# A change to a kernel

A Trainium2 kernel in raw Bass. Each change is traced through the code before it is run; then its result is given, and at the end why.

## The inputs

From the reference program:

~~~python
kernel_name = 'mk_flamingo_gated_d2_seqx_r2_8e8914'
~~~

The reference program's inputs, by name, type and shape:

~~~text
x: float32 [2, 2048, 512]
ctx_1024: float32 [2, 154, 512]
mask_Bx1xSxS2_ik1: int32 [2, 1, 2048, 154]
g_xattn: float32 [2]
g_ffn: float32 [2]
L0_xattn_wq: float32 [512, 512]
L0_xattn_wk: float32 [512, 512]
L0_xattn_wv: float32 [512, 512]
L0_xattn_wo: float32 [512, 512]
L0_xattn_bq: float32 [512]
L0_xattn_bk: float32 [512]
L0_xattn_bv: float32 [512]
L0_xattn_bo: float32 [512]
L0_ffn_gate_w: float32 [512, 64]
L0_ffn_shared_gate_w: float32 [512, 1]
L0_ffn_shared_gate_up_w: float32 [512, 2048]
L0_ffn_shared_down_w: float32 [1024, 512]
L0_ffn_expert_gate_up_w: float32 [64, 512, 512]
L0_ffn_expert_down_w: float32 [64, 256, 512]
L1_xattn_wq: float32 [512, 512]
L1_xattn_wk: float32 [512, 512]
L1_xattn_wv: float32 [512, 512]
L1_ffn_W_Q: float32 [512, 512]
L1_ffn_W_K: float32 [512, 512]
L1_ffn_W_O: float32 [512, 512]
L1_ffn_W_inv: float32 [512, 512]
L1_ffn_V_fwd: float32 [8, 512, 64]
L1_ffn_W_fwd: float32 [8, 512, 64]
L1_ffn_U_fwd: float32 [8, 512, 64]
L1_ffn_b_fwd: float32 [8, 512]
L1_ffn_V_inv: float32 [8, 512, 64]
L1_ffn_W_inv_exp: float32 [8, 512, 64]
L1_ffn_U_inv: float32 [8, 512, 64]
L1_ffn_b_inv: float32 [8, 512]
L1_ffn_router_w1: float32 [512, 512]
L1_ffn_router_b1: float32 [512]
L1_ffn_router_w2: float32 [8, 512]
L1_ffn_router_b2: float32 [8]
L1_ffn_alpha_bi: float32 []
L1_ffn_expert_bias: float32 [8]
~~~

## The kernel

This version passes the check below. Parts that the changes do not touch are left out, as marked.

~~~python
from contextlib import ExitStack
import concourse.bass as bass
from concourse import mybir
F32, F16, BF16 = mybir.dt.float32, mybir.dt.float16, mybir.dt.bfloat16
U32 = mybir.dt.uint32
ALU, ACT = mybir.AluOpType, mybir.ActivationFunctionType
AX = mybir.AxisListType
P = 128
D = 512
KT = D // P
BATCH, SEQ, CTX = 2, 2048, 154
T = BATCH * SEQ
BLK = 512
TPB = BLK // P
NBB = SEQ // BLK
HEADS, HD = 16, 32
HH = HEADS // 2
REM = CTX - P
HG = P // HD
E, TOPK, CAP = 64, 8, 256
SLOTS = E * CAP
EI = 256
IS = 1024
FB = IS // P
RH, KE, RR = 512, 8, 64
KR = KE * RR
WS = 256.0
EPS = 1e-5
BIG = 65536.0
EPL = 16
class Engine:
    def __init__(self, eng, sem):
        self.eng, self.sem, self.n = eng, sem, 0
    def mark(self, ins):
        ins.then_inc(self.sem, 1)
        self.n += 1
        return (self.sem, self.n)
    def need(self, *tokens):
        for sem, value in tokens:
            self.eng.wait_ge(sem, value)
class Port:
    def __init__(self, sem):
        self.sem, self.n = sem, 0
    def mark(self, ins):
        ins.then_inc(self.sem, 16)
        self.n += 16
        return (self.sem, self.n)
class SoftPort:
    def __init__(self, sem, per_turn):
        self.sem, self.per_turn, self.n, self.base = sem, per_turn, 0, 0
    def turn(self, g):
        self.base = g * self.per_turn
    def mark(self, ins):
        ins.then_inc(self.sem, 16)
        self.n += 16
        return (self.sem, self.base + self.n)
class Ring:
    def __init__(self, bufs):
        self.bufs = bufs
        self.reset()
    def reset(self):
        self.free, self.was, self.at = [()] * len(self.bufs), [()] * len(self.bufs), 0
    def take(self):
        i = self.at % len(self.bufs)
        self.at += 1
        free = self.free[i]
        assert free is not None, "taken before its last user gave it back"
        self.was[i], self.free[i] = free, None
        return self.bufs[i], i, free
    def give(self, i, *tokens):
        self.free[i] = tokens
class Core:
    def __init__(self, nc, ctx):
        self.nc, self.ctx = nc, ctx
        self.sems, self.ports, self.soft = [], [], []
        self.engines = []
        for name, engine in (("tensor", nc.tensor), ("scalar", nc.scalar), ("vector", nc.vector),
                             ("gpsimd", nc.gpsimd), ("sync", nc.sync)):
            sem = ctx.enter_context(nc.semaphore(f"s_{name}"))
            self.engines.append(Engine(engine, sem))
            self.sems.append(sem)
        self.pe, self.act, self.vec, self.pool, self.sp = self.engines
        self.idle = ctx.enter_context(nc.sbuf_tensor("idle", [P, 2], F32))
        nc.gpsimd.memset(self.idle[:, :], 0.0)
    def port(self, name):
        sem = self.ctx.enter_context(self.nc.semaphore(name))
        self.sems.append(sem)
        self.ports.append(Port(sem))
        return self.ports[-1]
    def soft_port(self, name, per_turn):
        self.soft.append(SoftPort(self.ctx.enter_context(self.nc.semaphore(name)), per_turn))
        return self.soft[-1]
    def meet(self):
        for p in self.ports:
            if p.n:
                self.sp.need((p.sem, p.n))
        for p in self.soft:
            if p.n:
                assert p.n == p.per_turn
                self.pool.need((p.sem, p.base + p.n))
        if any(p.n for p in self.soft):
            self.nc.gpsimd.tensor_tensor(self.idle[:, 0:1], self.idle[:, 1:2], self.idle[:, 1:2], ALU.add)
        self.nc.all_engine_barrier()
        for sem in self.sems:
            self.nc.sync.sem_clear(sem)
        self.nc.all_engine_barrier()
        for e in self.engines:
            e.n = 0
        for p in self.ports + self.soft:
            p.n = 0
def split3(c, out, lhs, rhs, ks, start=True, stop=True):
    n = len(ks)
    for i, k in enumerate(ks):
        for j, (a, b) in enumerate(((0, 0), (0, 1), (1, 0))):
            mm = c.nc.tensor.matmul(out, lhs(a, k), rhs(b, k), start=start and i == 0 and j == 0,
                                    stop=stop and i == n - 1 and j == 2)
    return mm
def load_split(c, stage, port, dst, src, after=()):
    c.sp.need(*after)
    got = port.mark(c.nc.sync.dma_start(stage, src))
    c.act.need(got)
    hi = c.act.mark(c.nc.scalar.activation(dst(0), stage, ACT.Copy, scale=WS))
    c.vec.need(hi, got)
    return (c.vec.mark(c.nc.vector.scalar_tensor_tensor(dst(1), stage, WS, dst(0), ALU.mult, ALU.subtract)),)
class NormBuffers:
    def __init__(self, c, ctx, tag, banks, turned=2, nx=3):
        nc = c.nc
        sb = lambda n, s, d: ctx.enter_context(nc.sbuf_tensor(f"{tag}_{n}", s, d))
# ... lines 129 to 138 left out
    def reset(self):
        for r in (self.x, self.z, self.zs, self.zT):
            r.reset()
def load_tokens(c, nb, src, row):
    x, i, free = nb.x.take()
    c.sp.need(*free)
    got = nb.px[i].mark(c.nc.sync.dma_start(
        x[:, :, :], src[bass.ds(row, BLK), :].rearrange("(t p) d -> p t d", p=P)))
    return x, i, got
def statistics(c, K, nb, w):
    nc, x = c.nc, w["x"]
# ... lines 150 to 155 left out
    c.act.need(tok)
    sd = c.act.mark(nc.scalar.activation(nb.sd[:, :], nb.mv[:, :, 1], ACT.Sqrt, bias=K.eps[:, 0:1]))
    c.vec.need(sd)
    w["rstd"] = c.vec.mark(nc.vector.reciprocal(nb.rstd[:, :], nb.sd[:, :]))
    w["zT"], w["zi"], w["zT_free"] = nb.zT.take()
    w["turned"] = []
def halves(c, nb, w, t, low):
    nc = c.nc
    z, i, free = nb.z.take()
    c.vec.need(w["rstd"], *free)
    w["x_done"] = c.vec.mark(nc.vector.tensor_scalar(z[:, :], w["x"][:, t, :], nb.mv[:, t, 0:1],
                                                     nb.rstd[:, t:t + 1], ALU.subtract, ALU.mult))
    zs, j, free = nb.zs.take()
    c.act.need(w["x_done"], *free)
    hi = c.act.mark(nc.scalar.copy(zs[:, 0, :], z[:, :]))
    low.need(hi)
    lo = low.mark(low.eng.tensor_tensor(zs[:, 1, :], z[:, :], zs[:, 0, :], ALU.subtract))
    nb.z.give(i, lo)
    w["zs", t] = (zs, j, lo)
# ... lines 175 to 177 left out
    bank, bi, free = nb.banks.take()
# ... lines 179 to 191 left out
def place(h):
    return (h % HG) * (HH // HG) + h // HG
class Consts:
    pass
def constants(c, ctx, I):
    nc, K = c.nc, Consts()
    sb = lambda n, s, d: ctx.enter_context(nc.sbuf_tensor(n, s, d))
    K.id32, K.id16, K.eps = sb("id32", [P, P], F32), sb("id16", [P, P], F16), sb("eps", [P, 1], F32)
    K.gates, K.tg, K.tgw = sb("gates", [P, 4], F32), sb("tg", [P, 4], F32), sb("tgw", [P, 4], F32)
    pg = c.port("gates_in")
    tok = c.pool.mark(nc.gpsimd.memset(K.id32[:, :], 0.0))
    c.pool.need(tok)
    tok = c.pool.mark(nc.gpsimd.affine_select(out=K.id32[:, :], in_=K.id32[:, :], compare_op=ALU.not_equal,
                                              fill=1.0, base=0, pattern=[[-1, P]], channel_multiplier=1))
    c.vec.need(tok)
    c.vec.mark(nc.vector.tensor_copy(K.id16[:, :], K.id32[:, :]))
    c.vec.mark(nc.vector.memset(K.eps[:, :], EPS))
    for i, g in enumerate((I["g_xattn"], I["g_ffn"])):
        got = pg.mark(nc.sync.dma_start(K.gates[:, 2 * i:2 * i + 2],
                                        g.rearrange("(a n) -> a n", a=1).broadcast_to([P, 2])))
        c.sp.need(got)
    c.act.need(got)
    tok = c.act.mark(nc.scalar.activation(K.tg[:, :], K.gates[:, :], ACT.Tanh))
    c.vec.need(tok)
    c.vec.mark(nc.vector.tensor_scalar(K.tgw[:, :], K.tg[:, :], 1.0 / WS, None, ALU.mult))
    c.meet()
    return K
def attention(c, K, I, layer, src, dst, R=None, oute=None):
    nc = c.nc
    L0 = layer == 0
    with ExitStack() as ctx:
        sb = lambda n, s, d: ctx.enter_context(nc.sbuf_tensor(f"at{layer}_{n}", s, d))
        port = lambda n: c.port(f"at{layer}_{n}")
        gen = Ring([ctx.enter_context(nc.psum_tensor(f"at{layer}_g{i}", [P, 512], F32)) for i in range(2)])
        trp = Ring([ctx.enter_context(nc.psum_tensor(f"at{layer}_t{i}", [P, 512], F32)) for i in range(2)])
        S = ctx.enter_context(nc.psum_tensor(f"at{layer}_S", [P, HH, 256], F32))
        nrm = NormBuffers(c, ctx, f"at{layer}", gen, turned=1, nx=4 if L0 else 3)
        wq = sb("wq", [P, 2, KT, D], F16)
        wk, wv = sb("wk", [P, KT, D], F32), sb("wv", [P, KT, D], F32)
        kctx = sb("kctx", [P, KT, CTX], F32)
        rctx = sb("rctx", [P, KT, P], F32)
        KTn = sb("KT", [P, KT, CTX], F32)
        V = sb("V", [P, HEADS, P], F32)
        VR = sb("VR", [P, KT, P], F32)
        qT = Ring([sb(f"qT{i}", [P, KT, BLK], F32) for i in range(2)])
        s = Ring([sb(f"s{i}", [P, HH, CTX], F32) for i in range(3)])
        prob = Ring([sb(f"p{i}", [P, HH * (P + HD)], F32) for i in range(2)])
        pT = Ring([sb(f"pT{i}", [P, HH + 2, BLK], F32) for i in range(2)])
        mx, sm, rs = (Ring([sb(f"{n}{i}", [P, HH], F32) for i in range(3)]) for n in ("mx", "sm", "rs"))
        pw, pk, pv, pc, pr = (port(n) for n in ("wq", "wk", "wv", "kctx", "rctx"))
        pst = [port(f"st{i}") for i in range(len(nrm.x.bufs))]
# ... lines 243 to 246 left out
        pv.mark(nc.sync.dma_start(wv[:, :, :], wv_d))
        if L0:
            wo = sb("wo", [P, 2, KT, D], F16)
            oT = Ring([sb(f"oT{i}", [P, 2, KT, BLK], F16) for i in range(1)])
            bq, bqs, bk = sb("bq", [P, KT], F32), sb("bqs", [P, KT], F32), sb("bk", [P, KT], F32)
            bv, bo, tbo = sb("bv", [P, D], F32), sb("bo", [P, D], F32), sb("tbo", [P, D], F32)
            limi = [sb(f"mi{i}", [P, TPB, CTX], mybir.dt.int32) for i in range(1)]
            lim = Ring([sb(f"lim{i}", [P, TPB, CTX], F32) for i in range(2)])
            pb, pm = port("bias"), port("mask")
            stage1 = qT.bufs[1]
            load_split(c, stage1[:, :, :], port("wo"), lambda h: wo[:, h, :, :],
# ... lines 258 to 261 left out
            for dstb, n in ((bv, "bv"), (bo, "bo")):
                got = pb.mark(nc.sync.dma_start(dstb[:, :], I[f"L0_xattn_{n}"].rearrange("(a n) -> a n", a=1)
                                                .broadcast_to([P, D])))
            c.vec.need(got)
            c.vec.mark(nc.vector.tensor_scalar(bqs[:, :], bq[:, :], HD ** -0.5, None, ALU.mult))
            c.vec.mark(nc.vector.tensor_scalar(tbo[:, :], bo[:, :], K.tg[:, 0:1], None, ALU.mult))
        else:
            oF = Ring([sb(f"oF{i}", [P, KT, BLK], F32) for i in range(1)])
        c.vec.mark(nc.vector.memset(V[:, :, :], 0.0))
        c.vec.mark(nc.vector.memset(VR[:, :, :], 0.0))
        for b in prob.bufs:
            c.pool.mark(nc.gpsimd.memset(b[:, :], 0.0))
        if not L0:
            rb = ReturnBuffers(c, ctx)
        c.meet()
        with nc.Fori(0, BATCH) as g:
            for r in (gen, trp, qT, s, prob, pT, mx, sm, rs, *((oT, lim) if L0 else (oF,))):
                r.reset()
            nrm.reset()
            if not L0:
                rb.turn(g)
            gotc = pc.mark(nc.sync.dma_start(kctx[:, :, :], I["ctxT"][bass.ds(g, 1), :, :]
# ... lines 284 to 287 left out
            def load(b):
                row = g * SEQ + b * BLK
                x, xi, got = load_tokens(c, nrm, src, row)
                w = blocks[b] = dict(x=x, xi=xi, got=got, row=row, tile=g * (SEQ // P) + b * TPB)
                if L0:
                    c.sp.need(*mask_free[0])
                    w["mask"] = pm.mark(nc.sync.dma_start(limi[0][:, :, :], I["mask"][bass.ds(row, BLK), :]
                                                          .rearrange("(t p) n -> p t n", p=P)))
            mask_free = [()]
            def limits(b):
                l, li, free = lim.take()
                c.vec.need(blocks[b]["mask"], *free)
                a = c.vec.mark(nc.vector.tensor_scalar(l[:, :, :], limi[0][:, :, :], 0.0, None, ALU.not_equal))
                mask_free[0] = (a,)
                c.vec.need(a)
                a = c.vec.mark(nc.vector.tensor_scalar(l[:, :, :], l[:, :, :], 1e30, -1e30, ALU.mult, ALU.add))
                c.vec.need(a)
                a = c.vec.mark(nc.vector.tensor_scalar(l[:, :, :], l[:, :, :], 100.0, None, ALU.add))
                blocks[b]["m"] = (l, li, a)
            def gather_returns_begin(b):
                begin_returns(c, R, rb, blocks[b])
            def gather_returns(b, t):
                gather_tile(c, rb, oute, blocks[b], t)
            def add_returns(b, t):
                add_tile(c, rb, blocks[b], t)
            def stats(b):
                statistics(c, K, nrm, blocks[b])
            def turn_z(b, t):
                turn_tile(c, K, nrm, blocks[b], t)
            def prepare(b, t):
                w = blocks[b]
                halves(c, nrm, w, t, c.vec)
                w["x_ready"] = w["x_done"]
                if L0:
                    c.pool.need(w["x_done"])
                    w["x_ready"] = c.pool.mark(nc.gpsimd.tensor_tensor(w["x"][:, t, :], w["x"][:, t, :],
                                                                       tbo[:, :], ALU.add))
            def project(b, m):
                w = blocks[b]
                if m == 0:
                    w["q"], w["qi"], free = qT.take()
                    c.act.need(*free)
                    c.pe.need(*w["turned"])
                bank, bi, free = gen.take()
                c.pe.need(*free)
                mm = split3(c, bank[:, :], lambda h, k: wq[:, h, k, m * P:(m + 1) * P],
                            lambda h, k: w["zT"][:, h, k, :], range(KT))
                tok = c.pe.mark(mm)
                c.act.need(tok)
                sc = HD ** -0.5 / WS
                if L0:
                    out = c.act.mark(nc.scalar.activation(w["q"][:, m, :], bank[:, :], ACT.Identity,
                                                          bias=bqs[:, m:m + 1], scale=sc))
                else:
                    out = c.act.mark(nc.scalar.activation(w["q"][:, m, :], bank[:, :], ACT.Copy, scale=sc))
                gen.give(bi, out)
                w["q_ready"] = out
                if m == KT - 1:
                    nrm.zT.give(w["zi"], tok)
            score_free = [()]
            def scores(b, u, t):
                w = blocks[b]
                c.pe.need(w["q_ready"], *score_free[0])
                for h in range(HH):
                    o, m = HD * (h % HG), 2 * u + h // HG
                    mm = nc.tensor.matmul(S[:, place(h), 0:CTX], w["q"][o:o + HD, m, t * P:(t + 1) * P],
                                          KTn[o:o + HD, m, :], start=True, stop=True)
                tok = c.pe.mark(mm)
                if (u, t) == (1, TPB - 1):
                    qT.give(w["qi"], tok)
                sb_, si, free = s.take()
                c.vec.need(*free)
                mxb, mi, free = mx.take()
                c.vec.need(*free)
                smb, smi, free = sm.take()
                c.vec.need(*free)
                rsb, ri, free = rs.take()
                c.vec.need(*free)
                c.vec.need(tok)
                if L0:
                    l, li, lt = w["m"]
                    c.vec.need(lt)
                    a = c.vec.mark(nc.vector.scalar_tensor_tensor(
                        sb_[:, :, :], S[:, :, 0:CTX], -100.0,
                        l[:, t:t + 1, :].broadcast_to([P, HH, CTX]), ALU.max, ALU.min))
                    score_free[0] = (a,)
                    if (u, t) == (1, TPB - 1):
                        lim.give(li, a)
                    c.vec.need(a)
                    top = c.vec.mark(nc.vector.tensor_reduce(mxb[:, :], sb_[:, :, :], AX.X, ALU.max))
                    c.pool.need(top)
                    sub = c.pool.mark(nc.gpsimd.tensor_tensor(
                        sb_[:, :, :], sb_[:, :, :], mxb[:, :, None].broadcast_to([P, HH, CTX]), ALU.subtract))
                else:
                    top = c.vec.mark(nc.vector.tensor_reduce(mxb[:, :], S[:, :, 0:CTX], AX.X, ALU.max))
                    c.vec.need(top)
                    sub = c.vec.mark(nc.vector.tensor_tensor(
                        sb_[:, :, :], S[:, :, 0:CTX], mxb[:, :, None].broadcast_to([P, HH, CTX]), ALU.subtract))
                    score_free[0] = (sub,)
                mx.give(mi, sub)
                return dict(b=b, u=u, t=t, s=sb_, si=si, sm=smb, smi=smi, rs=rsb, ri=ri, sub=sub)
            def exponentials(v):
                c.act.need(v["sub"])
                v["ex"] = c.act.mark(nc.scalar.activation(v["s"][:, :, :], v["s"][:, :, :], ACT.Exp))
            def probabilities(v):
                sb_, smb, rsb = v["s"], v["sm"], v["rs"]
                pb_, v["pi"], free = prob.take()
                c.pool.need(*free)
                v["p"] = pb_
                c.vec.need(v["ex"])
                a = c.vec.mark(nc.vector.tensor_reduce(smb[:, :], sb_[:, :, :], AX.X, ALU.add))
                c.vec.need(a)
                r = c.vec.mark(nc.vector.reciprocal(rsb[:, :], smb[:, :]))
                sm.give(v["smi"], r)
                c.pool.need(r)
                main = pb_[:, 0:HH * P].rearrange("p (h n) -> p h n", h=HH)
                rem = pb_[:, HH * P:].rearrange("p (j r n) -> p r j n", r=HG, n=HD)
                srem = sb_[:, :, P:CTX].rearrange("p (r j) n -> p r j n", r=HG)
                rrem = rsb[:, :].rearrange("p (r j) -> p r j", r=HG)[:, :, :, None]
                nc.gpsimd.tensor_tensor(main, sb_[:, :, 0:P], rsb[:, :, None].broadcast_to([P, HH, P]), ALU.mult)
                tok = c.pool.mark(nc.gpsimd.tensor_tensor(rem[:, :, :, 0:REM], srem,
                                                          rrem.broadcast_to([P, HG, HH // HG, REM]), ALU.mult))
                s.give(v["si"], tok)
                rs.give(v["ri"], tok)
                v["p_ready"] = tok
            def turn(v):
                w, u, t = blocks[v["b"]], v["u"], v["t"]
                if t == 0:
                    w["pT", u] = (*pT.take(), [])
                ptb, _, pT_free, outs = w["pT", u]
                c.pe.need(v["p_ready"])
                for j0 in range(0, HH + 2, 4):
                    n = min(4, HH + 2 - j0)
                    bank, bi, free = trp.take()
                    c.pe.need(*free)
                    for j in range(n):
                        mm = nc.tensor.transpose(bank[:, j * P:(j + 1) * P],
                                                 v["p"][:, (j0 + j) * P:(j0 + j + 1) * P], K.id32[:, :])
                    tok = c.pe.mark(mm)
                    e = c.vec if j0 == 8 else c.act
                    e.need(tok, *pT_free)
                    dst_ = ptb[:, j0:j0 + n, t * P:(t + 1) * P]
                    srcb = bank[:, 0:n * P].rearrange("p (j n) -> p j n", j=n)
                    out = e.mark(nc.vector.tensor_copy(dst_, srcb) if j0 == 8 else nc.scalar.copy(dst_, srcb))
                    trp.give(bi, out)
                    outs.append(out)
                prob.give(v["pi"], tok)
            def values(b, u, gi):
                w = blocks[b]
                ptb, pti, _, ready = w["pT", u]
                c.pe.need(*ready)
                if (u, gi) == (0, 0):
                    w["o"], w["oi"], free = (oT if L0 else oF).take()
                    c.act.need(*free)
                    c.vec.need(*(oT if L0 else oF).was[w["oi"]])
                    w["o_ready"] = []
                grp = 2 * u + gi
                bank, bi, free = gen.take()
                c.pe.need(*free)
                for j in range(HG):
                    nc.tensor.matmul(bank[:, :], V[:, grp * HG + j, :],
                                     ptb[:, place(gi * HG + j), :],
                                     start=(j == 0), stop=False)
                tok = c.pe.mark(nc.tensor.matmul(bank[:, :], VR[:, grp, :], ptb[:, HH + gi, :],
                                                 start=False, stop=True))
                c.act.need(tok)
                if L0:
                    hi = c.act.mark(nc.scalar.copy(w["o"][:, 0, grp, :], bank[:, :]))
                    c.vec.need(hi)
                    out = c.vec.mark(nc.vector.tensor_tensor(w["o"][:, 1, grp, :], bank[:, :],
                                                             w["o"][:, 0, grp, :], ALU.subtract))
                else:
                    out = c.act.mark(nc.scalar.copy(w["o"][:, grp, :], bank[:, :]))
# ... lines 461 to 464 left out
            def finish(b, tiles):
# ... lines 466 to 468 left out
                for t in tiles:
                    bank, bi, free = gen.take()
                    c.pe.need(*free)
                    if L0:
                        mm = split3(c, bank[:, :], lambda h, k: w["o"][:, h, k, t * P:(t + 1) * P],
                                    lambda h, k: wo[:, h, k, :], range(KT))
# ... lines 475 to 480 left out
                    out = c.vec.mark(nc.vector.scalar_tensor_tensor(
                        x[:, t, :], bank[:, :], K.tgw[:, 0:1] if L0 else K.tg[:, 1:2], x[:, t, :],
                        ALU.mult, ALU.add))
                    gen.give(bi, out)
                if TPB - 1 not in tiles:
                    return
                (oT if L0 else oF).give(w["oi"], tok)
                c.sp.need(out)
                st = pst[xi].mark(nc.sync.dma_start(
# ... lines 490 to 494 left out
            for m in range(KT):
                bank, bi, free = gen.take()
                c.pe.need(*free)
                for k in range(KT):
                    mm = nc.tensor.matmul(bank[:, 0:CTX], wk[:, k, m * P:(m + 1) * P], kctx[:, k, :],
                                          start=(k == 0), stop=(k == KT - 1))
                tok = c.pe.mark(mm)
                c.vec.need(tok)
                if L0:
                    out = c.vec.mark(nc.vector.tensor_scalar(KTn[:, m, :], bank[:, 0:CTX], bk[:, m:m + 1],
                                                             None, ALU.add))
                else:
                    out = c.vec.mark(nc.vector.tensor_copy(KTn[:, m, :], bank[:, 0:CTX]))
                gen.give(bi, out)
            for rem in range(2):
# ... lines 510 to 516 left out
                for h in range(HG):
# ... lines 518 to 520 left out
                    i_ = bank[:, :].rearrange("p (g h n) -> p g h n", g=KT, h=HG)[rows, :, h, :]
                    if L0:
                        b_ = bv[:, :].rearrange("p (g h n) -> p g h n", g=KT, h=HG)[rows, :, h, :]
                        out = c.vec.mark(nc.vector.tensor_tensor(o, i_, b_, ALU.add))
                    else:
                        out = c.vec.mark(nc.vector.tensor_copy(o, i_))
                gen.give(bi, out)
            c.pe.need(out)
            UPB = 2 * TPB
            units = [(b, u, t) for b in range(NBB) for u in range(2) for t in range(TPB)]
            steps = len(units) + 9
            tasks = {n: [] for n in range(-1, steps)}
            def plan(n, f, *args):
                tasks[max(n, -1)].append((f, args))
            for b in range(NBB):
                n = b * UPB
                if b:
                    plan(n - (15 if L0 else 10), load, b)
                if L0:
                    plan(n - 7, limits, b)
                else:
                    plan(n - 10, gather_returns_begin, b)
                    for t in range(TPB):
                        plan(n + (-10, -9, -7, -6)[t], gather_returns, b, t)
                        plan(n + (-8, -7, -6, -5)[t], add_returns, b, t)
                early = 6 if L0 else 0
                plan(n - 5 - early, stats, b)
                for t in range(TPB):
                    plan(n - 4 + t // 2 - early, prepare, b, t)
                    plan(n - 3 + t // 2 - early, turn_z, b, t)
                for m in range(KT):
                    plan(n + ((-8, -7, -6, -5) if L0 else (-2, -2, -1, -1))[m], project, b, m)
                for u in range(2):
                    for gi in range(2):
                        plan(n + TPB * (u + 1) + 3 + gi, values, b, u, gi)
                for t in range(TPB):
                    plan(n + UPB + 5 + (min(t, 2) if L0 else 0), finish, b, [t])
            for f, args in tasks[-1]:
                f(*args)
            v = {}
            for n in range(steps):
                if n - 3 in v:
                    turn(v[n - 3])
                if n - 2 in v:
                    probabilities(v[n - 2])
                if n < len(units):
                    v[n] = scores(*units[n])
                if n - 1 in v:
                    exponentials(v[n - 1])
                for f, args in tasks[n]:
                    f(*args)
            c.meet()
class Routing:
    def __init__(self, nc, ctx):
        sb = lambda n, s, d: ctx.enter_context(nc.sbuf_tensor(n, s, d))
        self.slots = sb("slots", [P, T // P, TOPK], U32)
        self.weights = sb("weights", [P, T // P, TOPK], F32)
def shared_and_route(c, K, I, R, src, dst, zrows, ids):
    nc = c.nc
    with ExitStack() as ctx:
        sb = lambda n, s, d: ctx.enter_context(nc.sbuf_tensor(f"sh_{n}", s, d))
        port = lambda n: c.port(f"sh_{n}")
        ps = lambda n, s: ctx.enter_context(nc.psum_tensor(f"sh_{n}", s, F32))
        gen = Ring([ps(f"g{i}", [P, 512]) for i in range(3)])
        gu = Ring([ps(f"gu{i}", [P, 2, 512]) for i in range(2)])
        LG = ps("LG", [P, TPB, E + 1])
        nrm = NormBuffers(c, ctx, "sh", gen)
        wgu, wdn = sb("wgu", [P, 2, KT, 2 * IS], F16), sb("wdn", [P, 2, FB, D], F16)
        wgt = sb("wgt", [P, 2, KT, E + 1], F16)
        actT = sb("actT", [P, 2, FB, BLK], F16)
        act32 = Ring([sb(f"a{i}", [P, BLK], F32) for i in range(2)])
        silu = Ring([sb(f"si{i}", [P, BLK], F32) for i in range(2)])
        stage = nrm.x.bufs
        pw, pst, pz, psc = port("w"), [port(f"st{i}") for i in range(3)], port("z"), [c.soft_port(f"sh_sc{i}", 16 * TPB * TOPK * NBB // 2) for i in range(2)]
        pzs = [port(f"zs{i}") for i in range(2)]
        tri, ones = sb("tri", [P, P], BF16), sb("ones", [P, P], BF16)
        one32 = sb("one32", [P, P], F32)
        iexp, iexpi = sb("iexp", [P, E], F32), sb("iexpi", [P, E], mybir.dt.int32)
        tokf, toki = sb("tokf", [P, TPB], F32), sb("toki", [P, TPB], mybir.dt.int32)
        tokb = Ring([sb(f"tk{i}", [P, TPB], F32) for i in range(2)])
        count, countb, sum4 = sb("count", [P, E], F32), sb("countb", [P, E], BF16), sb("sum4", [P, E], F32)
        ex, rep = sb("ex", [P, TPB, E], F32), sb("rep", [P, TPB, E], F32)
        M = sb("M", [P, TPB, E], BF16)
        top, idx, idxf = sb("top", [P, TPB, TOPK], F32), sb("idx", [P, TPB, TOPK], U32), sb("idxf", [P, TPB, TOPK], F32)
        mx, sm, rs = sb("mx", [P, TPB], F32), sb("sm", [P, TPB], F32), sb("rs", [P, TPB], F32)
        w8, slot, far = sb("w8", [P, TPB, TOPK], F32), sb("slot", [P, TPB, E], F32), sb("far", [P, TPB, E], F32)
        eq, slotk = sb("eq", [P, TPB, TOPK, E], F32), sb("slotk", [P, TPB, TOPK], F32)
        kept = sb("kept", [P, TPB, TOPK], F32)
        slotu = Ring([sb(f"su{i}", [P, TPB, TOPK], U32) for i in range(2)])
        sg = sb("sg", [P, TPB], F32)
        wgu_d = I["L0_ffn_shared_gate_up_w"].rearrange("(k p) n -> p k n", p=P)
        wdn_d = I["L0_ffn_shared_down_w"].rearrange("(k p) n -> p k n", p=P)
        last = ()
        for n in range(4):
# ... lines 615 to 620 left out
        load_split(c, stage[0][:, :, 0:E + 1], pw, lambda h: wgt[:, h, :, :],
                   I["gates65"].rearrange("(k p) n -> p k n", p=P), after=last)
        a = c.pool.mark(nc.gpsimd.memset(one32[:, :], 1.0))
        c.pool.need(a)
        a = c.pool.mark(nc.gpsimd.affine_select(out=one32[:, :], in_=one32[:, :], compare_op=ALU.is_gt, fill=0.0,
                                                base=0, pattern=[[1, P]], channel_multiplier=-1))
        b = c.pool.mark(nc.gpsimd.iota(iexpi[:, :], pattern=[[CAP, E]], base=0, channel_multiplier=0))
        b = c.pool.mark(nc.gpsimd.iota(toki[:, :], pattern=[[P, TPB]], base=0, channel_multiplier=1))
        c.vec.need(a, b)
        c.vec.mark(nc.vector.tensor_copy(tri[:, :], one32[:, :]))
# ... lines 631 to 639 left out
        with nc.Fori(0, BATCH) as g:
# ... lines 641 to 643 left out
            for q in psc:
                q.turn(g)
            blocks, held = {}, dict(route=(), scat=(), actT=(), LG=(), pos=())
            def load(b):
                row = g * SEQ + b * BLK
                x, xi, got = load_tokens(c, nrm, src, row)
                blocks[b] = dict(x=x, xi=xi, got=got, row=row)
            def keep_rows(b, t):
                w = blocks[b]
                halves(c, nrm, w, t, c.vec)
                zs, j, lo = w["zs", t]
                c.sp.need(lo)
                w["stored", t] = pzs[j].mark(nc.sync.dma_start(
                    zrows[bass.ds(w["row"] + t * P, P), :], zs[:, :, :].rearrange("p h d -> p (h d)")))
            def turn_rows(b, t):
                turn_tile(c, K, nrm, blocks[b], t, stored=(blocks[b]["stored", t],))
            def logits(b):
                w = blocks[b]
                c.pe.need(*w["turned"], *held["LG"])
                for t in range(TPB):
                    mm = split3(c, LG[:, t, :], lambda h, k: w["zT"][:, h, k, t * P:(t + 1) * P],
                                lambda h, k: wgt[:, h, k, :], range(KT))
                w["logits"] = c.pe.mark(mm)
            def choose(b):
                w = blocks[b]
                v = nc.vector
                c.vec.need(w["logits"], *held["route"])
                a = c.vec.mark(v.tensor_reduce(mx[:, :], LG[:, :, 0:E], AX.X, ALU.max))
                c.vec.need(a)
                a = c.vec.mark(v.tensor_tensor(ex[:, :, :], LG[:, :, 0:E], mx[:, :, None].broadcast_to([P, TPB, E]),
                                               ALU.subtract))
                c.act.need(a, w["logits"])
                e1 = c.act.mark(nc.scalar.activation(ex[:, :, :], ex[:, :, :], ACT.Exp, scale=1.0 / WS))
                e2 = c.act.mark(nc.scalar.activation(sg[:, :], LG[:, :, E], ACT.Exp, scale=-1.0 / WS))
                held["LG"] = (a, e2)
                c.vec.need(e1)
                for t in range(TPB):
                    a = c.vec.mark(v.max(top[:, t, :], ex[:, t, :]))
                c.vec.need(a)
                for t in range(TPB):
                    c.vec.mark(v.max_index(idx[:, t, :], top[:, t, :], ex[:, t, :]))
                    a = c.vec.mark(v.match_replace(rep[:, t, :], top[:, t, :], ex[:, t, :], -1.0))
                b_ = c.vec.mark(v.tensor_reduce(sm[:, :], top[:, :, :], AX.X, ALU.add))
                c.vec.need(a)
                w["chosen"] = c.vec.mark(v.tensor_scalar(M[:, :, :], rep[:, :, :], 0.0, None, ALU.is_lt))
                c.vec.mark(v.tensor_scalar(idxf[:, :, :], idx[:, :, :], float(CAP), None, ALU.mult))
                c.vec.need(b_)
                a = c.vec.mark(v.reciprocal(rs[:, :], sm[:, :]))
                c.vec.need(a, e2)
                c.vec.mark(v.tensor_tensor(w8[:, :, :], top[:, :, :], rs[:, :, None].broadcast_to([P, TPB, TOPK]),
                                           ALU.mult))
                a = c.vec.mark(v.tensor_scalar(sg[:, :], sg[:, :], 1.0, None, ALU.add))
                c.vec.need(a)
                a = c.vec.mark(v.reciprocal(sg[:, :], sg[:, :]))
                c.vec.need(a)
                w["sg"] = c.vec.mark(v.tensor_scalar(sg[:, :], sg[:, :], K.tgw[:, 2:3], None, ALU.mult))
            def positions(b):
                w = blocks[b]
# ... lines 702 to 712 left out
                c.vec.need(tok)
                a = c.vec.mark(v.tensor_tensor(slot[:, :, :], pos, iexp[:, None, :].broadcast_to([P, TPB, E]), ALU.add))
                b_ = c.vec.mark(v.tensor_scalar(far[:, :, :], pos, float(CAP), BIG, ALU.is_ge, ALU.mult))
                gen.give(bi, b_)
                c.vec.need(b_)
                a = c.vec.mark(v.tensor_tensor(slot[:, :, :], slot[:, :, :], far[:, :, :], ALU.max))
                d = c.vec.mark(v.tensor_reduce(sum4[:, :], M[:, :, :].rearrange("p t e -> p e t"), AX.X, ALU.add))
                c.vec.need(d)
                d = c.vec.mark(v.tensor_tensor(count[:, :], count[:, :], sum4[:, :], ALU.add))
                c.vec.need(d)
                d = c.vec.mark(v.tensor_copy(countb[:, :], count[:, :]))
                held["pos"] = (d,)
                shape = [P, TPB, TOPK, E]
                a = c.vec.mark(v.tensor_tensor(eq[:, :, :, :], iexp[:, None, None, :].broadcast_to(shape),
                                               idxf[:, :, :, None].broadcast_to(shape), ALU.is_equal))
                c.vec.need(a)
                a = c.vec.mark(v.tensor_tensor(eq[:, :, :, :], eq[:, :, :, :],
                                               slot[:, :, None, :].broadcast_to(shape), ALU.mult))
                c.vec.need(a)
                a = c.vec.mark(v.tensor_reduce(slotk[:, :, :], eq[:, :, :, :], AX.X, ALU.add))
                c.vec.need(a)
                su, si, free = slotu.take()
                c.vec.need(*free)
                tk, ti, free = tokb.take()
# ... lines 737 to 741 left out
                c.vec.need(a)
                c.vec.mark(v.tensor_scalar(tokf[:, :], tokf[:, :], float(BLK), None, ALU.add))
                k = c.vec.mark(v.tensor_scalar(kept[:, :, :], slotk[:, :, :], BIG, K.tg[:, 2:3], ALU.is_lt, ALU.mult))
                c.vec.need(k)
                k = c.vec.mark(v.tensor_tensor(R.weights[:, tl, :], w8[:, :, :], kept[:, :, :], ALU.mult))
                held["route"] = (k, tok)
                c.pool.need(a)
                for t in range(TPB):
                    for j in range(TOPK):
                        s_ = psc[si].mark(nc.gpsimd.indirect_dma_start(
                            ids, bass.IndirectOffsetOnAxis(su[:, t, j:j + 1], 0), tk[:, t:t + 1], None,
                            bounds_check=SLOTS - 1, oob_is_err=False))
                slotu.give(si, s_)
                tokb.give(ti, s_)
            def up(b, f):
# ... lines 757 to 771 left out
                a = c.vec.mark(nc.vector.scalar_tensor_tensor(a_[:, :], bank[:, 1, :], 1.0 / WS, si_[:, :],
                                                              ALU.mult, ALU.mult))
                gu.give(bi, s_, a)
                silu.give(sii, a)
# ... lines 776 to 780 left out
            def low(b):
                a_, ai, hi, f = blocks[b]["a"]
                c.vec.need(hi)
                lo = c.vec.mark(nc.vector.tensor_tensor(actT[:, 1, f, :], a_[:, :], actT[:, 0, f, :], ALU.subtract))
                act32.give(ai, lo)
                blocks[b]["lo"] = lo
            def down(b):
# ... lines 788 to 790 left out
                for t in range(TPB):
# ... lines 792 to 797 left out
                    out = c.vec.mark(nc.vector.scalar_tensor_tensor(x[:, t, :], bank[:, :], sg[:, t:t + 1],
                                                                    x[:, t, :], ALU.mult, ALU.add))
                    gen.give(bi, out)
                held["actT"] = (tok,)
# ... lines 802 to 834 left out
def experts(c, K, I, zrows, ids, oute):
    nc = c.nc
    with ExitStack() as ctx:
        sb = lambda n, s, d: ctx.enter_context(nc.sbuf_tensor(f"ex_{n}", s, d))
        port = lambda n: c.port(f"ex_{n}")
        ps = lambda n, s: ctx.enter_context(nc.psum_tensor(f"ex_{n}", s, F32))
        NS = CAP // P
        EK = EI // P
# ... lines 843 to 852 left out
        xT = Ring([sb(f"xT{i}", [P, 2, KT, CAP], F16) for i in range(2)])
        silu, a32 = (Ring([sb(f"{n}{i}", [P, EK, CAP], F32) for i in range(2)]) for n in ("si", "a"))
        aT = Ring([sb(f"aT{i}", [P, 2, EK, CAP], F16) for i in range(2)])
        o32 = Ring([sb(f"oo{i}", [P, NS, D], F32) for i in range(2)])
# ... lines 857 to 860 left out
        bank, _, free = tr.take()
# ... lines 862 to 866 left out
        with nc.Fori(0, E // EPL) as g:
# ... lines 868 to 871 left out
            ci = c.vec.mark(nc.vector.tensor_copy(cols[:, :], idxu[:, bass.ds(g * (EPL * NS), EPL * NS)]))
            ex = {}
            def fetch(e):
                q = ex[e] = {}
                q["s1"], q["i1"], free = st1.take()
                c.sp.need(*free)
# ... lines 878 to 886 left out
                for s in range(NS):
# ... lines 888 to 890 left out
                    n = e * NS + s
                    gx = px[xi].mark(nc.gpsimd.indirect_dma_start(
                        x[:, :, :, :].rearrange("p h k n -> p (h k n)"), None, zrows,
                        bass.IndirectOffsetOnAxis(cols[:, n:n + 1], 0)))
                    q["x"].append((x, xi, gx))
            def split_weights(e):
                q = ex[e]
                q["w1"], q["j1"], free = w1.take()
                c.act.need(q["g1"], *free)
                q["w1r"] = []
                for k in range(0, KT, 2):
# ... lines 902 to 904 left out
                    q["w1r"].append(c.vec.mark(nc.vector.scalar_tensor_tensor(
                        q["w1"][:, 1, k:k + 2, :], q["s1"][:, k:k + 2, :], WS, q["w1"][:, 0, k:k + 2, :],
                        ALU.mult, ALU.subtract)))
                st1.give(q["i1"], q["w1r"][-1])
                q["w2"], q["j2"], free = w2.take()
# ... lines 910 to 912 left out
                q["w2r"] = c.vec.mark(nc.vector.scalar_tensor_tensor(
                    q["w2"][:, 1, :, :], q["s2"][:, :, :], WS, q["w2"][:, 0, :, :], ALU.mult, ALU.subtract))
                st2.give(q["i2"], q["w2r"])
            def turn_rows(e):
                q = ex[e]
                xt, q["xti"], xT_free = xT.take()
                q["xT"], q["xTr"] = xt, []
# ... lines 920 to 934 left out
            def up(e):
                q = ex[e]
                bank, bi, free = gu.take()
                c.pe.need(*q["xTr"], *q["w1r"], *free)
                for f in range(2 * EK):
                    mm = split3(c, bank[:, f // EK, (f % EK) * CAP:(f % EK + 1) * CAP],
                                lambda h, k: q["w1"][:, h, k, f * P:(f + 1) * P],
                                lambda h, k: q["xT"][:, h, k, :], range(KT))
                q["up"] = tok = c.pe.mark(mm)
                w1.give(q["j1"], tok)
                xT.give(q["xti"], tok)
                q["bank"], q["bi"] = bank, bi
            def activate(e):
                q = ex[e]
                si_, sii, free = silu.take()
                c.act.need(q["up"], *free)
                G, U = (q["bank"][:, j, :].rearrange("p (k n) -> p k n", k=EK) for j in range(2))
# ... lines 952 to 954 left out
                a = c.vec.mark(nc.vector.scalar_tensor_tensor(a_[:, :, :], U, 1.0 / WS, si_[:, :, :],
                                                              ALU.mult, ALU.mult))
                gu.give(q["bi"], s_, a)
                silu.give(sii, a)
# ... lines 959 to 962 left out
                q["aTr"] = c.vec.mark(nc.vector.tensor_tensor(at[:, 1, :, :], a_[:, :, :], at[:, 0, :, :],
                                                              ALU.subtract))
                a32.give(ai, q["aTr"])
                q["aT"], q["ati"] = at, ati
            def down(e):
                q = ex[e]
                c.pe.need(q["aTr"], q["w2r"])
                o, oi, free = o32.take()
# ... lines 971 to 1007 left out
class ReturnBuffers:
    def __init__(self, c, ctx):
        nc = c.nc
        sb = lambda n, s, d: ctx.enter_context(nc.sbuf_tensor(f"rt_{n}", s, d))
        self.rows = Ring([sb(f"g{i}", [P, TOPK, D], F32) for i in range(2)])
        self.slots, self.weights = sb("at", [P, TPB, TOPK], U32), sb("w", [P, TPB, TOPK], F32)
        self.ports = [c.soft_port(f"rt_p{i}", 16 * TOPK * TPB * NBB // 2) for i in range(2)]
        for b in self.rows.bufs:
            c.vec.mark(nc.vector.memset(b[:, :, :], 0.0))
    def turn(self, g):
        self.rows.reset()
        self.gathered, self.added = (), ()
        for q in self.ports:
            q.turn(g)
def begin_returns(c, R, rb, w):
    nc = c.nc
    c.vec.need(*rb.gathered, *rb.added)
    w["slots"] = c.vec.mark(nc.vector.tensor_copy(rb.slots[:, :, :], R.slots[:, bass.ds(w["tile"], TPB), :]))
    w["weights"] = c.vec.mark(nc.vector.tensor_copy(rb.weights[:, :, :], R.weights[:, bass.ds(w["tile"], TPB), :]))
def gather_tile(c, rb, oute, w, t):
    buf, bi, free = rb.rows.take()
    c.pool.need(w["slots"], *free)
    for k in range(TOPK):
        tok = rb.ports[bi].mark(c.nc.gpsimd.indirect_dma_start(
            buf[:, k, :], None, oute, bass.IndirectOffsetOnAxis(rb.slots[:, t, k:k + 1], 0),
            bounds_check=SLOTS - 1, oob_is_err=False))
    rb.gathered = (tok,)
    w["rows", t] = (buf, bi, tok)
def add_tile(c, rb, w, t):
    x = w["x"]
    buf, bi, tok = w["rows", t]
    c.vec.need(w["got"], w["weights"], tok)
    for k in range(TOPK):
        a = c.vec.mark(c.nc.vector.scalar_tensor_tensor(x[:, t, :], buf[:, k, :], rb.weights[:, t, k:k + 1],
                                                        x[:, t, :], ALU.mult, ALU.add))
        c.vec.need(a)
    rb.rows.give(bi, a)
    rb.added = (a,)
def fused_experts(c, K, I, src, dst):
    nc = c.nc
    PS = 1.0 / 64.0
    with ExitStack() as ctx:
        sb = lambda n, s, d: ctx.enter_context(nc.sbuf_tensor(f"fe_{n}", s, d))
        port = lambda n: c.port(f"fe_{n}")
        ps = lambda n, s: ctx.enter_context(nc.psum_tensor(f"fe_{n}", s, F32))
# ... lines 1053 to 1055 left out
        NJ = 2 * KR // P
# ... lines 1057 to 1068 left out
        sel32, sel = sb("sel32", [2 * KE, NJ, P], F32), sb("sel", [2 * KE, NJ, P], F16)
        lg, ex = sb("lg", [P, TPB, 2, KE], F32), sb("exr", [P, TPB, 2, KE], F32)
        mx, sm, rs = (sb(n, [P, TPB, 2], F32) for n in ("mx", "sm", "rs"))
        wr = sb("wr", [P, TPB, 2, KE], F32)
        wT = Ring([sb(f"wT{i}", [2 * KE, 2, BLK], F16) for i in range(2)])
# ... lines 1074 to 1085 left out
        small(r2[:, :, :], I["L1_ffn_router_w2T"].rearrange("(k p) m -> p k m", p=P))
        with nc.allow_non_contiguous_dma(reason="a bias by feature, once"):
            small(b1[:, :], I["L1_ffn_router_b1"].rearrange("(k p) -> p k", p=P))
        row = lambda n, w: I["L1_ffn_" + n].rearrange("(a n) -> a n", a=1).broadcast_to([P, w])
# ... lines 1090 to 1093 left out
        def fetch(name):
            b, i, free = xs.take()
            c.sp.need(*free)
            return b, i, pl[3 + i].mark(nc.sync.dma_start(b[:, :, :], view(name)))
# ... lines 1098 to 1140 left out
        bank, bi, free = gen.take()
# ... lines 1142 to 1172 left out
            def load(b):
                row_ = g * SEQ + b * BLK
                x, xi, got = load_tokens(c, nrm, src, row_)
                blocks[b] = dict(x=x, xi=xi, got=got, row=row_)
# ... lines 1177 to 1191 left out
            def halve(b):
                w = blocks[b]
                c.act.need(w["scan"], *held["czs"])
                for k in range(KT):
                    hi = c.act.mark(nc.scalar.copy(czs[:, 0, k, :], w["cz"][:, k, :]))
                    c.pool.need(hi)
                    w["czs"] = c.pool.mark(nc.gpsimd.tensor_tensor(czs[:, 1, k, :], w["cz"][:, k, :],
                                                                   czs[:, 0, k, :], ALU.subtract))
                w["cz_used"] = (w["czs"],)
# ... lines 1201 to 1368 left out
def program(nc, I, out):
    scratch = lambda n, s, d: nc.dram_tensor(n, s, d, kind="Internal").ap()
# ... lines 1371 to 1373 left out
    with ExitStack() as ctx:
        c = Core(nc, ctx)
        K = constants(c, ctx, I)
        R = Routing(nc, ctx)
# ... lines 1378 to 1380 left out
        attention(c, K, I, 1, xp, x3, R=R, oute=oute)
# ... lines 1382 to 1408 left out
def kernel(**inputs):
    import concourse.bacc as _bacc
    from concourse.bass_utils import run_bass_kernel_spmd as _run
    nc = _bacc.Bacc("TRN2", target_bir_lowering=False, num_devices=1)
    arrays = layout(inputs)
    I = {n: nc.dram_tensor(n, v.shape, mybir.dt.from_np(v.dtype), kind="ExternalInput").ap()
         for n, v in arrays.items()}
    out = nc.dram_tensor("out", (T, D), F32, kind="ExternalOutput").ap()
    program(nc, I, out)
    r = _run(nc, [arrays], core_ids=[0])
    return r.results[0]["out"].reshape(BATCH, SEQ, D)
~~~

## The check

Each version is built for the chip and then run in the instruction-level simulator with its race detector on. The run must end, and the outputs must be finite and agree with the reference within bounds. A version can fail by a data race, a semaphore race, a deadlock, NaN or inf, wrong values, a read of memory that it has not written, or a refusal by the build. The simulator fills memory that was never written with NaN and refuses most reads of bytes that still belong to an earlier tile.

## Change 1, to the kernel above

~~~diff
--- before.py
+++ after.py
@@ -356,11 +356,11 @@
                 if (u, t) == (1, TPB - 1):
                     qT.give(w["qi"], tok)
                 sb_, si, free = s.take()
-                c.vec.need(*free)
+                (c.vec if L0 else c.act).need(*free)
                 mxb, mi, free = mx.take()
                 c.vec.need(*free)
                 smb, smi, free = sm.take()
-                c.vec.need(*free)
+                c.act.need(*free)
                 rsb, ri, free = rs.take()
                 c.vec.need(*free)
                 c.vec.need(tok)
@@ -375,31 +375,29 @@
                         lim.give(li, a)
                     c.vec.need(a)
                     top = c.vec.mark(nc.vector.tensor_reduce(mxb[:, :], sb_[:, :, :], AX.X, ALU.max))
-                    c.pool.need(top)
-                    sub = c.pool.mark(nc.gpsimd.tensor_tensor(
-                        sb_[:, :, :], sb_[:, :, :], mxb[:, :, None].broadcast_to([P, HH, CTX]), ALU.subtract))
                 else:
                     top = c.vec.mark(nc.vector.tensor_reduce(mxb[:, :], S[:, :, 0:CTX], AX.X, ALU.max))
-                    c.vec.need(top)
-                    sub = c.vec.mark(nc.vector.tensor_tensor(
-                        sb_[:, :, :], S[:, :, 0:CTX], mxb[:, :, None].broadcast_to([P, HH, CTX]), ALU.subtract))
-                    score_free[0] = (sub,)
-                mx.give(mi, sub)
-                return dict(b=b, u=u, t=t, s=sb_, si=si, sm=smb, smi=smi, rs=rsb, ri=ri, sub=sub)
+                c.vec.need(top)
+                neg = c.vec.mark(nc.vector.tensor_scalar(mxb[:, :], mxb[:, :], -1.0, None, ALU.mult))
+                return dict(b=b, u=u, t=t, s=sb_, si=si, mx=mxb, mi=mi, sm=smb, smi=smi, rs=rsb, ri=ri, neg=neg)
             def exponentials(v):
-                c.act.need(v["sub"])
-                v["ex"] = c.act.mark(nc.scalar.activation(v["s"][:, :, :], v["s"][:, :, :], ACT.Exp))
+                c.act.need(v["neg"])
+                for h in range(HH):
+                    v["ex"] = c.act.mark(nc.scalar.activation(
+                        v["s"][:, h, :], v["s"][:, h, :] if L0 else S[:, h, 0:CTX], ACT.Exp,
+                        bias=v["mx"][:, h:h + 1], accum_out=v["sm"][:, h:h + 1]))
+                mx.give(v["mi"], v["ex"])
+                if not L0:
+                    score_free[0] = (v["ex"],)
             def probabilities(v):
                 sb_, smb, rsb = v["s"], v["sm"], v["rs"]
                 pb_, v["pi"], free = prob.take()
                 c.pool.need(*free)
                 v["p"] = pb_
                 c.vec.need(v["ex"])
-                a = c.vec.mark(nc.vector.tensor_reduce(smb[:, :], sb_[:, :, :], AX.X, ALU.add))
-                c.vec.need(a)
                 r = c.vec.mark(nc.vector.reciprocal(rsb[:, :], smb[:, :]))
                 sm.give(v["smi"], r)
-                c.pool.need(r)
+                c.pool.need(r, v["ex"])
                 main = pb_[:, 0:HH * P].rearrange("p (h n) -> p h n", h=HH)
                 rem = pb_[:, HH * P:].rearrange("p (j r n) -> p r j n", r=HG, n=HD)
                 srem = sb_[:, :, P:CTX].rearrange("p (r j) n -> p r j n", r=HG)
~~~

### Trace

1. The diff, hunk by hunk.
   - `scores`: the wait for a free `s` slot moves to ACT when layer is 1. The wait for a free `sm` slot moves from Vector to ACT.
   - `scores`, L0 branch: the Pool subtraction of the maximum from `sb_` is gone, with `c.pool.need(top)`.
   - `scores`, L1 branch: the Vector subtraction from `S` into `sb_` is gone, and with it `score_free[0] = (sub,)`. `S` is [P, 8, 256] F32, four PSUM banks, one copy.
   - Both branches: `neg` is written in place over `mxb`. The `mx.give` leaves `scores`.
   - `exponentials`: eight ACT instructions replace one, with `bias` from `mx` and `accum_out` into `sm`. L1 reads `S` directly. `mx.give` and, for L1, `score_free[0]` are set here.
   - `probabilities`: the Vector sum is gone; Pool waits for `r` and `v["ex"]`.

2. Operand legality. `scale` is left at its default and `bias=v["mx"][:, h:h + 1]` is a [P, 1] F32 SBUF operand. The Trainium skill's ScalarE page gives `func(scale * in + bias)` with a per-partition pointer bias and an accumulator output. ACT may read PSUM. `S[:, h, 0:CTX]` is 154 contiguous elements at byte offset 1024·h, within one bank. Output `v["s"][:, h, :]` is SBUF. All are legal.

3. Arithmetic in L0. `mxb` holds max, then `-max` after `c.vec.need(top)`. exp(s − max) is unchanged. With a fully masked row, every s is −1e30, the bias is +1e30, and the result is exp(0) = 1 as before. The accumulator sums 154 results along the free dimension, replacing the `tensor_reduce` with add over the same elements. All eight columns of `sm` are written, h = 0..7, before `reciprocal` waits for the last `ex`.

4. L0 slots. For unit 3, slot 0 of `mx` was given in `exponentials(v[0])` at step 1, before `scores(3)` at step 3, so the assertion holds. Vector waits for that `ex` before the reduce rewrites `mxb`. Slot 0 of `sm` is given at step 2 with `r`, and `c.act.need(*free)` sits in the ACT stream at step 3, ahead of the exponentials of unit 3 at step 4. Slot 0 of `s` is given at step 2 with Pool's `tok`; Vector waits on it before the clamp writes. ACT rewrites `s` in place only after `neg`, which follows `top`.

5. L0 and `S`. Is `S` released too early? The only reader is the `scalar_tensor_tensor` marked `a`, and `score_free[0] = (a,)` remains. `scores(1)` on PE waits for `a` of unit 0. L0 closes with that line.

6. L1 `s` and `sm`. The first writer of `sb_` is now ACT, and `(c.vec if L0 else c.act).need(*free)` puts the wait on the writer. Pool reads `sb_` after `c.pool.need(r, v["ex"])`. These hold.

7. L1 and `S`, question: does the PE of unit n wait for the readers of unit n−1? The removed `score_free[0] = (sub,)` was set inside `scores`, before the next call. Now the token is set in `exponentials`. The driver loop runs `v[n] = scores(*units[n])` and only afterwards `exponentials(v[n - 1])`.
   - Step 0: `score_free[0]` is `()`. PE writes the eight heads of `S` for unit (0,0,0). Vector waits for PE's `tok`, reduces `S` into `mxb`, then writes `neg`. No `exponentials` runs at step 0.
   - Step 1: `scores(0,0,1)` runs first. `c.pe.need(w["q_ready"], *score_free[0])` expands to `q_ready` alone, because `score_free[0]` is still `()`. PE writes all eight heads of `S` again. Then `exponentials(v[0])` makes ACT wait for unit 0's `neg` and read `S[:, h, 0:CTX]`, and sets the token.
   - Step 2: PE for unit 2 waits for `ex` of unit 0. Then ACT is to read `S` for unit 1.

8. Could another wait order PE at step 1? `turn(v[n - 3])` starts at step 3. `tasks[0]` holds nothing of block 0's preparation, since its negative steps are clamped to −1; block 1 in L1 has `project` at steps 6, 6, 7, 7, and the first `values` is at step 7. So PE's stream goes from the last matmul of unit 0 to the first of unit 1, with only an already satisfied `q_ready`. Vector's `tensor_reduce` of `S` for unit 0 waits for PE's first token, but nothing makes PE wait for the reduce. The reduce and the second set of matmuls are unordered on the same four banks. ACT's eight reads also have no wait toward or from PE's second set.

9. Middle trip, n = 12: PE waits for `ex` of unit 10 and, through `turn(v[9])`, for `p_ready` of unit 9. Neither covers `top` or `ex` of unit 11, issued on Vector at step 11 and on ACT at step 12. The last trip, n = 31, waits for `ex` of unit 29 and is the same. The distance is one unit short throughout, with a single `S`.

10. Consequences. A PE write meeting a Vector or ACT read in one bank and quadrant is what the Trainium skill's PSUM page calls a collision; independently it is an unordered write and read of the same bytes. If PE wins, the exponentials of unit n−1 use the scores of unit n, so wrong values would follow too. Is there a deadlock? PE at n waits for `ex` of n−2, which waits for `neg` of n−2, which waits for PE at n−2: no cycle. ACT's wait for the free `s` slot is on Pool's work of unit n−3, issued at step n−1, also without a cycle.

11. Weighing. L0, which comes first, looks sound: its riskiest access, ACT's accumulator write into `sm`, is closed by `c.act.need(*free)` and `c.vec.need(v["ex"])`. L1 has a missing order on every unit from the second on, PE writes of `S` against Vector's reduce and ACT's exponentials of the preceding unit. The race is present on any schedule and is met before any comparison of outputs. The forecast is a data race on `S` in the second attention layer.

Verdict before the run: it fails with a data race (chance of passing: 3 in 100).

### Result

The version failed with a data race.

~~~text
PsumBankConflict: PSUM bank conflict (core 0): DVE READ(at1_S) and the earlier PE WRITE(at1_S) both use PSUM bank 4, partitions 0-31, and nothing orders them: the earlier instruction is PE instruction #10422 and engine DVE is only synchronized with PE instructions through #10417.
Prior Instruction I-10298 :  PE Matmult out=[dt.float32@at1_S_set+256:[[2048, 128], [1, 154]]] in=[dt.float32@at1_KT_set+154:[[616, 32], [1, 154]], dt.float32@at1_qT0_set+640:[[2048, 32], [1, 128]]] start_tensor_calc=True stop_tensor_calc=True tile_size=(32, 128) tile_position=(0, 0) 
Current Instruction I-10269 : DVE TensorReduce wait:S[s_tensor]>=15 out=[dt.float32@at1_mx0_set:[[8, 128], [1, 8]]] in=[dt.float32@at1_S_set:[[2048, 128], [256, 8], [1, 154]]] op=AluOpType.max axis=AxisListType.X  update:S[s_vector]++1
~~~

## Trying a fix

Steps 7 and 8 found this. The write at `qT0_set+640` is m = 1, t = 1, so unit (0,0,1) overwrites `at1_S` bank 4 (#10422), while unit 0's reduce into `at1_mx0` is ordered only through #10417. The repair must issue unit n−1's exponentials, which set `score_free[0]`, before `scores(n)`.

~~~diff
--- before.py
+++ after.py
@@ -562,8 +562,8 @@
                 if n - 2 in v:
                     probabilities(v[n - 2])
+                if n - 1 in v:
+                    exponentials(v[n - 1])
                 if n < len(units):
                     v[n] = scores(*units[n])
-                if n - 1 in v:
-                    exponentials(v[n - 1])
                 for f, args in tasks[n]:
                     f(*args)
~~~

PE at unit n now waits for `ex` of unit n−1, which follows that unit's `neg` and reduce, so both readers of `S` are covered. Every token waited on is issued earlier, so no cycle arises. Ring gives still precede takes, and layer 0 keeps its order of ACT instructions. The remaining risk is a value fault in the accumulator sums or the masked rows, which the race hid; it looks small. Chance of passing: 88 in 100.

The patched version passed the check.

The run confirms that issuing `exponentials(v[n - 1])` before `scores(n)` clears the race in the simulator; the patched version was not run on a chip. The patch cures the fault. It gives up the overlap of layer 1's next score matmuls with the preceding unit's exponentials, because one token releases the whole of `S`; with `gen` and `trp`, PSUM's eight banks hold no second copy. Layer 0's share of the reordering was not tested alone.

## Why change 1 failed

The rule that decides the case comes from the message and the Trainium skill's PSUM page: two engines that use one bank and quadrant must be ordered. The page measured PE writes against Vector reads raising an error with wrong data, so a chip is exposed too. Before the change, `score_free[0] = (sub,)` was set inside `scores`, and Vector's `sub` followed the reduce, so the next unit's matmuls waited for both readers of `S`.

The trace in hindsight. The forecast before the first run was right, and step 7 decided it, with step 8 ruling out another wait.

Step 11 is too wide: it puts a missing order "on every unit from the second on, PE writes of `S` against Vector's reduce". At step 13 four calls of `finish` take banks from the two-buffer `gen`, so `c.pe.need(*free)` waits for a Vector `out` issued after unit 13's reduce. Before unit 14 that reduce is therefore ordered; ACT's `ex` of unit 13 still is not.

Step 9 misses a path of the same kind, so its "one unit short throughout" is too wide for the reduce as well. The third bank that `turn` takes from the two-buffer `trp` makes PE wait for an ACT copy of the same call. An ACT wait for Vector in the preceding step's tasks then reaches PE. At step 12 `prepare` calls `halves`, where ACT waits for `x_done`, issued on Vector after unit 12's reduce, so that reduce is ordered before unit 13's matmuls. For the step's own n = 12, `stats` at step 11 does the same for unit 11's `top` if the token that ACT waits for there is Vector's; the lines that set it are left out. ACT's `ex` of the preceding unit stays unordered in each case.

The patched version passes with the layer 0 lines of the change kept, which fits steps 3 to 5. The message does not name the ACT part of the race, but the patched order covers it as well.

To carry over. When a buffer's release token moves into a later pipeline stage, check in the driver loop that this stage is called before the next writer of the same buffer reads the token, or that another wait orders that writer after the last reader. With a single copy, as for `S`, that writer belongs to the very next unit.
